# A change to a kernel

A Trainium2 kernel in raw Bass. Each change is traced through the code before it is run; then its result is given, and at the end why.

## The inputs

The reference program's inputs, by name, type and shape:

~~~text
L0_attn_hidden_states: float32 [8, 512, 128]
L0_attn_W_in: float32 [128, 256]
L0_attn_W_xproj: float32 [128, 40]
L0_attn_W_dt: float32 [8, 128]
L0_attn_b_dt: float32 [128]
L0_attn_A_log: float32 [128, 16]
L0_attn_D: float32 [128]
L0_attn_W_out: float32 [256, 128]
L0_attn_K_x: float32 [128, 1, 4]
L0_attn_b_x: float32 [128]
L0_attn_K_z: float32 [128, 1, 4]
L0_attn_b_z: float32 [128]
L0_ffn_router_w: float32 [16, 128]
L0_ffn_bias: float32 [16]
L0_ffn_gate_w: float32 [16, 128, 128]
L0_ffn_up_w: float32 [16, 128, 128]
L0_ffn_down_w: float32 [16, 128, 128]
L0_ffn_sh_gate_w: float32 [128, 256]
L0_ffn_sh_up_w: float32 [128, 256]
L0_ffn_sh_down_w: float32 [256, 128]
~~~

## The kernel

This version passes the check below. Parts that the changes do not touch are left out, as marked.

~~~python
# ... lines 1 to 6 stand in the diff
ALU = mybir.AluOpType
ACT = mybir.ActivationFunctionType
AX = mybir.AxisListType
P = 128
D = 128
BATCH, SEQ = 8, 512
TT = SEQ // P
E, NSH = 16, 2
NE = E + NSH
# ... lines 16 to 19 left out
NS, RANK, TAPS = 16, 8, 4
# ... lines 21 to 24 left out
PAIRS = NS // 2
ALL_PAIRS = BATCH * PAIRS
RING = 4
SUM_LAG = 3
# ... lines 29 to 31 left out
def need(eng, sem, n):
    if n > 0:
        eng.wait_ge(sem, n)
class Steps:
    def __init__(self, eng, sem, base):
        self.eng, self.sem, self.base, self.n = eng, sem, base, 0
# ... lines 38 to 40 left out
    def settle(self):
        need(self.eng, self.sem, self.base + self.n)
def program(nc, x_in, w_in, w_xproj, w_dt, b_dt, a_log, d_skip, w_out, k_x, b_x, k_z, b_z,
            router_w, route_bias, gate_w, up_w, down_w, sh_gate_w, sh_up_w, sh_down_w, out):
    ctx = ExitStack()
    with ctx:
        def sb(name, shape, dt=FP32):
            return ctx.enter_context(nc.sbuf_tensor(name, shape, dt))
# ... lines 49 to 64 left out
        before = sb("before", [P, GROUPS, GROUPS])
        same_tile = sb("same_tile", [P, 2 * TT, E])
        xt = sb("xt", [P, 2, SEQ])
        with nc.sbuf_tensor("states", [P, 2, 2, SEQ], FP32) as states:
            pass
        x_parts = sb("x_parts", [P, 2, 2, SEQ], F32R)
        x_hi, x_lo = x_parts[:, :, 0], x_parts[:, :, 1]
# ... lines 72 to 80 stand in the diff
        th = sb("th", [P, 2 * TT, E])
        score = sb("score", [P, 2 * TT, E])
        biased = sb("biased", [P, 2 * TT, E])
# ... lines 84 to 106 left out
        w_out_sb = sb("w_out_sb", [P, 2, D])
        b_x_sb = sb("b_x_sb", [P, 1])
        b_z_sb = sb("b_z_sb", [P, 1])
# ... lines 110 to 124 left out
        setup = Setup(nc, ctx, shared)
        norm = Norm(nc, ctx, shared)
        f1 = Ffn(nc, ctx, shared, 0, setup, norm, c_dram[0], None)
        mamba = Mamba(nc, ctx, shared, setup, norm, c2_dram, f1)
        f2 = Ffn(nc, ctx, shared, 1, setup, norm, c_dram[1], out)
        f1.after, f2.mamba = mamba, mamba
        with nc.Block() as block:
# ... lines 132 to 155 left out
            def _(ae):
                f1.act_front(ae)
                head = mamba.act_head(ae)
                for g, _ in enumerate(f1.act_blocks(ae)):
# ... lines 160 to 165 left out
                    if g in HEAD_ACT:
                        next(head)
                front = f2.act_front_pieces(ae)
# ... lines 169 to 174 stand in the diff
                        next(tail)
                f2.act_last(ae)
            @block.vector
            def _(dve):
# ... lines 179 to 181 left out
                for g, _ in enumerate(f1.dve_blocks(dve)):
                    if g in (3, 5):
                        setup.dve_low_part(dve, 3 if g == 3 else 4)
                    if g in HEAD_DVE:
                        next(head)
                front = f2.dve_front_pieces(dve)
# ... lines 188 to 194 stand in the diff
                tail = mamba.dve_tail(dve)
                for g, _ in enumerate(f2.dve_blocks(dve)):
# ... lines 197 to 200 left out
            def _(pe):
# ... lines 202 to 209 left out
                front = f2.pe_front_pieces(pe)
# ... lines 211 to 213 left out
                tail = mamba.pe_tail(pe)
                next(tail)
                for g, _ in enumerate(f2.pe_blocks(pe)):
# ... lines 217 to 230 stand in the diff
    SELECTS = 1 + PARTS
    def __init__(self, nc, ctx, m):
        self.nc, self.m = nc, m
        def sem(name):
            return ctx.enter_context(nc.semaphore(name))
        self.x_loaded = [sem("x_first"), sem("x_second"), sem("x_rest")]
        self.router_loaded, self.bias_loaded, self.small_loaded = (
            sem("router_loaded"), sem("bias_loaded"), sem("small_loaded"))
# ... lines 239 to 241 left out
        self.selector_done, self.edges = sem("selector_done"), sem("edges")
        self.hi_done, self.lo_pool, self.lo_dve = sem("hi_done"), sem("lo_pool"), sem("lo_dve")
        self.taps_done, self.xp_pe, self.xp_act = sem("taps_done"), sem("xp_pe"), sem("xp_act")
# ... lines 245 to 274 left out
        for dst, src in small:
# ... lines 276 to 314 left out
        for n, (a, _) in enumerate(self.CHUNKS):
# ... lines 316 to 360 left out
        dst, src = (m["w_xp_t"][:, :], misc[0:RANK, 0:P]) if step == 0 else (m["w_delta"][:, :], misc[:, 0:P])
# ... lines 362 to 370 left out
class Norm:
    ROW_STEPS = 2 * TT
    def __init__(self, nc, ctx, m):
        self.nc, self.m = nc, m
        def sem(name):
            return ctx.enter_context(nc.semaphore(f"norm_{name}"))
        self.step, self.mv_ready, self.var_ready, self.rstd_ready = (
            sem("step"), sem("mv_ready"), sem("var_ready"), sem("rstd_ready"))
        self.shift_ready, self.xn_ready, self.xt_ready = sem("shift_ready"), sem("xn_ready"), sem("xt_ready")
    def dve_stats(self, dve, r):
        nc, m = self.nc, self.m
        q, steps = r % 2, Steps(dve, self.step, r * TT)
        for t in range(TT):
            steps.do(nc.vector.bn_stats(m["stats"][:, q, t, :], m["x_sb"][:, r % BATCH, t, :]))
    def dve_aggregate(self, dve, r):
        nc, m = self.nc, self.m
        dve.wait_ge(self.step, (r + 1) * TT)
        for t in range(TT):
            last = nc.vector.bn_aggr(m["mean_var"][:, r % 2, t, :], m["stats"][:, r % 2, t, :])
        last.then_inc(self.mv_ready, 1)
    def pool_root(self, pool, r, rows):
# ... lines 392 to 397 stand in the diff
        nc.gpsimd.tensor_tensor(m["rstd"][:, q, :], m["var_eps"][:, q, :], m["minus_half"][:, q, :], ALU.pow
                                ).then_inc(self.rstd_ready, rows)
    def dve_shift(self, dve, r, rows):
        nc, m = self.nc, self.m
        q = slice(r % 2, r % 2 + rows)
        dve.wait_ge(self.rstd_ready, r + rows)
        nc.vector.scalar_tensor_tensor(m["shift"][:, q, :], m["mean_var"][:, q, :, 0], -1.0, m["rstd"][:, q, :],
                                       ALU.mult, ALU.mult).then_inc(self.shift_ready, rows)
    def act_apply(self, ae, r):
        nc, m = self.nc, self.m
        q = r % 2
        ae.wait_ge(self.shift_ready, r + 1)
        need(ae, self.xt_ready, r - 1)
        for t in range(TT):
            last = nc.scalar.activation(m["xn"][:, q, t, :], m["x_sb"][:, r % BATCH, t, :], ACT.Identity,
                                        scale=m["rstd"][:, q, t:t + 1], bias=m["shift"][:, q, t:t + 1])
        last.then_inc(self.xn_ready, 1)
    def pe_transpose(self, pe, r, dst):
        nc, m = self.nc, self.m
        pe.wait_ge(self.xn_ready, r + 1)
# ... lines 418 to 426 stand in the diff
        bank = m["bank"]
        self.h_bank, self.u_bank, self.s_bank = bank[0], bank[1], bank[2]
        self.acc, self.misc = bank[3][:, 0, :], bank[3][:, 1, :]
        self.misc_reader = None
        self.mamba = self.after = None
        def sem(name):
            return ctx.enter_context(nc.semaphore(f"f{p + 1}_{name}"))
# ... lines 434 to 437 left out
        self.acc_read, self.ot_ready, self.x_added = sem("acc_read"), sem("ot_ready"), sem("x_added")
        self.xt_copied, self.logits_ready, self.tanh_ready, self.score_ready = (
            sem("xt_copied"), sem("logits_ready"), sem("tanh_ready"), sem("score_ready"))
        self.x_hi_ready, self.x_lo_ready = sem("x_hi_ready"), sem("x_lo_ready")
        self.comb_ready, self.ct_ready, self.ct_copied, self.ct_stored = (
            sem("comb_ready"), sem("ct_ready"), sem("ct_copied"), sem("ct_stored"))
        self.c_loaded = [sem(f"c_loaded{n}") for n in range(C_SLOTS)]
# ... lines 445 to 462 stand in the diff
            for e in range(E):
                if self.mamba and r == 0 and e < C_SLOTS:
                    sp.wait_ge(self.mamba.mul_done, ALL_PAIRS - RING + e // 2 + 1)
# ... lines 466 to 493 left out
    def pool_blocks(self, pool):
        m = self.m
# ... lines 496 to 501 stand in the diff
                                             ALU.subtract).then_inc(self.lo_ready, 1)
                r, step = self.step_of(g)
                if step == 2:
# ... lines 505 to 508 left out
    def act_copy_xt(self, ae, r):
        nc, m = self.nc, self.m
        ae.wait_ge(self.norm.xt_ready, self.first + r + 1)
        need(ae, self.x_lo_ready, r - 1)
        nc.scalar.activation(m["xt"][:, r % 2], self.misc, ACT.Copy).then_inc(self.xt_copied, 1)
# ... lines 514 to 517 left out
    def act_scores(self, ae, r, rows):
        nc, m = self.nc, self.m
        b, tiles = self.rows_before(r), slice(TT * (r % 2), TT * (r % 2 + rows))
        flat = lambda v: v[:, tiles].rearrange("p t e -> p (t e)")
        ae.wait_ge(self.logits_ready, b + 1)
        nc.scalar.activation(flat(m["th"]), self.misc[:, 0:rows * TT * E], ACT.Tanh, scale=0.5
                             ).then_inc(self.tanh_ready, 1)
        ae.wait_ge(self.tanh_ready, b + 1)
        nc.scalar.activation(flat(m["score"]), flat(m["th"]), ACT.Copy, scale=0.5, bias=0.5
                             ).then_inc(self.score_ready, 1)
    def act_copy_ct(self, ae, r):
# ... lines 529 to 535 stand in the diff
        self.nc.scalar.activation(self.m["out_t"][:, :], self.acc, ACT.Copy, scale=0.5).then_inc(self.acc_read, 1)
    def act_front(self, ae):
        norm, setup = self.norm, self.setup
# ... lines 539 to 548 left out
    def act_front_pieces(self, ae):
        norm = self.norm
        norm.act_apply(ae, self.first)
        yield
        norm.act_apply(ae, self.first + 1)
# ... lines 554 to 563 stand in the diff
        yield
    def act_blocks(self, ae):
        nc, m, norm = self.nc, self.m, self.norm
        if self.p:
            nc.scalar.preload_act_table_set("silu_and_others")
        for i in range(BATCH):
            for k in range(NE):
# ... lines 571 to 584 left out
                for j in ([g - 1] if g else []) + ([g] if g == BLOCKS - 1 else []):
                    ae.wait_ge(self.act_ready, j + 1)
                    need(ae, self.down_done, j - LAG + 1)
                    nc.scalar.activation(m["act_hi"][:, j % LAG], m["act"][:, j % 2], ACT.Copy
# ... lines 589 to 613 stand in the diff
    def act_last(self, ae):
        self.act_read_acc(ae, BATCH - 1)
    def dve_route(self, dve, r, rows):
        nc, m = self.nc, self.m
        b, nt = self.rows_before(r), rows * TT
# ... lines 619 to 630 left out
        s.settle()
        b4, at = grouped(biased), 0
        for gap in range(1, EPG):
# ... lines 634 to 694 stand in the diff
        nc.vector.scalar_tensor_tensor(comb, picked, ROUTE_SCALE, total.unsqueeze(2).broadcast_to([P, nt, E]),
# ... lines 696 to 698 left out
    def dve_front(self, dve):
        norm, setup = self.norm, self.setup
# ... lines 701 to 707 left out
        for _ in self.dve_route(dve, 0, 1):
            pass
    def dve_front_pieces(self, dve):
        norm = self.norm
        for r in range(2):
            norm.dve_stats(dve, self.first + r)
            norm.dve_aggregate(dve, self.first + r)
# ... lines 715 to 723 stand in the diff
        self.nc.vector.tensor_tensor(m["x_sb"][:, i], m["x_sb"][:, i], src.rearrange("p (t d) -> p t d", t=TT),
                                     ALU.add).then_inc(self.x_added, 1)
    def dve_last(self, dve, src):
# ... lines 727 to 733 stand in the diff
                dve.wait_ge(self.sg_ready, g + 1)
# ... lines 735 to 745 left out
                                        ALU.mult).then_inc(self.act_ready, 1)
# ... lines 747 to 755 stand in the diff
                if step in (1, 2):
# ... lines 757 to 766 stand in the diff
            pe.wait_ge(*self.misc_reader)
        self.misc_reader = sem, n
    def pe_transpose_xn(self, pe, r):
        self.onto_misc(pe, self.xt_copied, r + 1)
        self.norm.pe_transpose(pe, self.first + r, self.misc)
    def pe_logits(self, pe, r, rows):
        nc, m = self.nc, self.m
        self.onto_misc(pe, self.tanh_ready, self.rows_before(r) + 1)
        pe.wait_ge(self.xt_copied, r + rows)
        for n in range(rows * TT):
            q, t = (r + n // TT) % 2, n % TT
            last = nc.tensor.matmul(self.misc[:, n * E:(n + 1) * E], m["xt"][:, q, t * P:(t + 1) * P],
                                    m["router_sb"][:, :], start=True, stop=True)
        last.then_inc(self.logits_ready, 1)
    def pe_transpose_comb(self, pe, r):
        nc, m = self.nc, self.m
        self.onto_misc(pe, self.ct_copied, r + 1)
        pe.wait_ge(self.comb_ready, self.rows_before(r) + 1)
        for t in range(TT):
            last = nc.tensor.transpose(self.misc[0:E, t * P:(t + 1) * P], m["comb"][:, TT * (r % 2) + t, :],
                                       m["ident"][:, :])
        last.then_inc(self.ct_ready, 1)
# ... lines 789 to 797 left out
        first, last = k == 0, k == NE - 1
# ... lines 799 to 819 left out
    def pe_front(self, pe):
        pe.wait_ge(self.setup.idents, 4)
        self.pe_transpose_xn(pe, 0)
        pe.wait_ge(self.setup.router_loaded, 16)
        self.pe_logits(pe, 0, 1)
# ... lines 825 to 838 stand in the diff
            for k in range(NE):
                g = i * NE + k
                if self.p == 0 and i == 0:
                    self.setup.pe_wait_parts(pe, k)
                if self.mamba and g == 0:
                    pe.wait_ge(self.mamba.scan_done, ALL_PAIRS - 1)
# ... lines 845 to 848 left out
                if self.mamba and g == 0:
                    pe.wait_ge(self.mamba.scan_done, ALL_PAIRS)
                need(pe, self.act_ready, g - 1)
# ... lines 852 to 875 stand in the diff
            self.pe_down(pe, j)
        self.onto_misc(pe, self.x_added, BATCH)
        self.pe_transpose_out(pe, BATCH - 1, self.misc)
# ... lines 879 to 885 stand in the diff
        self.b_bank = bank[0], bank[1]
        self.y_acc, self.misc = bank[2][:, 0, :], bank[2][:, 1, :]
        self.front = bank[3]
# ... lines 889 to 894 left out
        last = room[:, (RING + 2) * size:(RING + 2) * size + SEQ]
# ... lines 896 to 906 stand in the diff
        self.soft_act, self.soft_mul, self.du_ready = sem("soft_act"), sem("soft_mul"), sem("du_ready")
        self.b_ready, self.decay_ready, self.zeroed = sem("b_ready"), sem("decay_ready"), sem("zeroed")
        self.in_done, self.scan_done, self.mul_done, self.sum_done = (
            sem("in_done"), sem("scan_done"), sem("mul_done"), sem("sum_done"))
        self.y_ready, self.out_ready, self.x_added = sem("y_ready"), sem("out_ready"), sem("x_added")
# ... lines 912 to 931 left out
    def pool_low_rows(self, pool, r):
        pool.wait_ge(self.rows_copied, 2 * (r + 1))
        low = self.m["bc_parts"][0:2 * NS, r % 2, :]
        self.nc.gpsimd.tensor_tensor(low, self.bc_rows[0:2 * NS, :], low.bitcast(FP32),
                                     ALU.subtract).then_inc(self.parts_ready, 1)
    def pool_soft(self, pool, r):
# ... lines 938 to 945 stand in the diff
        count.settle()
# ... lines 947 to 951 left out
        yield
# ... lines 953 to 958 stand in the diff
        nc, m = self.nc, self.m
        for i in range(BATCH):
            softening = self.pool_soft(pool, i + 1)
# ... lines 962 to 995 stand in the diff
                             ).then_inc(self.rows_copied, 1)
        nc.scalar.activation(self.bc_rows[0:4 * NS, :], src[0:4 * NS, :], ACT.Copy).then_inc(self.rows_copied, 1)
    def act_soft(self, ae, r, src, then=None):
        nc, m = self.nc, self.m
        absolute, relu, e, factors = self.soft_bufs if r else self.first_bufs
# ... lines 1001 to 1003 left out
        s.do(nc.scalar.activation(absolute, src, ACT.Abs, bias=m["b_dt_sb"][:, 0:1]))
        s.do(nc.scalar.activation(relu, src, ACT.Relu, bias=m["b_dt_sb"][:, 0:1]))
# ... lines 1006 to 1008 left out
        s.do(nc.scalar.activation(e, absolute, ACT.Exp, scale=-1.0))
# ... lines 1010 to 1017 stand in the diff
        yield
        if r == 0:
            return
        for n, factor in enumerate(factors):
            scale = LOG1P_SCALE if n == len(factors) - 1 else 1.0
            s.do(nc.scalar.activation(factor, factor, ACT.Identity, scale=scale,
                                      bias=m["log_consts"][:, 2 * n + 1:2 * n + 2]))
        assert s.n == self.ACT_SOFT
        yield
    def act_decays(self, ae, g):
# ... lines 1028 to 1037 left out
    def act_copy_y(self, ae, i):
        ae.wait_ge(self.sum_done, (i + 1) * PAIRS)
        need(ae, self.out_ready, i)
        self.nc.scalar.activation(self.m["y_sb"][:, :], self.y_acc, ACT.Copy).then_inc(self.y_ready, 1)
    def act_head(self, ae):
        misc = self.f1.misc
        self.norm.act_apply(ae, BATCH)
        yield
        self.norm.act_apply(ae, BATCH + 1)
# ... lines 1047 to 1053 stand in the diff
        softening = self.act_soft(ae, 0, misc, "silu_and_others")
        next(softening)
        yield
# ... lines 1057 to 1094 stand in the diff
        yield
    def dve_head(self, dve):
        nc, m, norm = self.nc, self.m, self.norm
# ... lines 1098 to 1100 left out
        yield
        norm.dve_stats(dve, BATCH + 1)
# ... lines 1103 to 1108 stand in the diff
        dve.wait_ge(self.soft_act, self.SQUARES)
        for n, ((_, b), square) in enumerate(zip(LOG1P, squares)):
# ... lines 1111 to 1131 left out
    def dve_add(self, dve, i):
        m = self.m
        dve.wait_ge(self.out_ready, i + 1)
        self.nc.vector.tensor_tensor(m["x_sb"][:, i], m["x_sb"][:, i], self.misc.rearrange("p (t d) -> p t d", t=TT),
                                     ALU.add).then_inc(self.x_added, 1)
    def dve_pairs(self, dve):
        nc, norm = self.nc, self.norm
        flat = lambda v: v.rearrange("p s l -> p (s l)")
        self.dve_input(dve, 0)
        for i in range(BATCH):
            for n in range(PAIRS):
                g = i * PAIRS + n
                dve.wait_ge(self.decay_ready, 2 * g + 2)
                dve.wait_ge(self.in_done, g + 1)
                need(dve, self.sum_done, g - RING + 1)
# ... lines 1147 to 1162 stand in the diff
        yield
    def pe_conv(self, pe, r, h, taps, dst):
        nc, m = self.nc, self.m
        pe.wait_ge(self.xt_copied, r + 1)
        for k in taps:
            last = nc.tensor.matmul(dst, m["w_tap"][:, h, k, :], m["x_pad"][:, k:k + SEQ],
                                    start=(k == 0), stop=(k == TAPS - 1))
        if TAPS - 1 in taps:
            last.then_inc(self.conv_z if h else self.conv_x, 1)
# ... lines 1172 to 1197 left out
    def pe_add_states(self, pe, g):
        n = g % PAIRS
        pe.wait_ge(self.mul_done, g + 1)
        for s in range(2):
            last = self.nc.tensor.matmul(self.y_acc, self.m["ident"][:, :], self.state(g).rearrange(
                "p s l -> p s l")[:, s, :], start=False, stop=(n == PAIRS - 1 and s == 1), skip_group_check=True)
        last.then_inc(self.sum_done, 1)
# ... lines 1205 to 1240 stand in the diff
        pe.wait_ge(self.setup.selector_done, 1)
        pe.wait_ge(f1.sg_ready, BLOCKS)
        self.pe_spread(pe, 0)
        f1.pe_down(pe, BLOCKS - 2)
# ... lines 1245 to 1294 stand in the diff
            self.pe_add_states(pe, g)
            yield
# ... lines 1297 to 1324 left out
~~~

## The check

Each version is built for the chip and then run in the instruction-level simulator with its race detector on. The run must end, and the outputs must be finite and agree with the reference within bounds. A version can fail by a data race, a semaphore race, a deadlock, NaN or inf, wrong values, a read of memory that it has not written, or a refusal by the build. The simulator fills memory that was never written with NaN and refuses most reads of bytes that still belong to an earlier tile. The race detector takes semaphore waits and drains, with what follows from them, as order. Queue order serves between TensorE's matmuls and transposes, except in the row-tile case below; on another engine it does not order a compute instruction's write after an earlier compute instruction's read, whatever the distance. It also counts as data races, when nothing orders them, two engines on one PSUM bank and 32-partition quadrant, reads included; two matmuls from different row tiles of one tiling mode into one bank and quadrant; and two Pool instructions in which different Q7 cores both read or both write the same 16 partitions, the cores being counted from each operand's start partition. A wait on an engine's compute instruction covers its earlier compute instructions. Most reads of SBUF or PSUM bytes last written under another tensor's name are refused, padding included.

## Change 1, to the kernel above

~~~diff
--- before.py
+++ after.py
@@ -1,6 +1,7 @@
 import numpy as np
 import concourse.bass as bass
 from concourse import mybir
+from collections import namedtuple
 from contextlib import ExitStack
 FP32 = mybir.dt.float32
 F32R = mybir.dt.float32r
@@ -72,9 +73,11 @@
         sg = sb("sg", [P, 2, SEQ])
         act = sb("act", [P, 2, SEQ])
         act_hi = sb("act_hi", [P, LAG, SEQ], F32R)
+        with nc.sbuf_tensor("z_third", [P, SEQ], FP32) as z_third:
+            pass
         act_lo = sb("act_lo", [P, LAG, SEQ], F32R)
         out_t = sb("out_t", [P, SEQ])
-        c_rows = sb("c_rows", [E, 2, SEQ])
+        c_rows = sb("c_rows", [4 * NS, 2, SEQ])
         c_ring = sb("c_ring", [P, C_SLOTS, SEQ])
         c_dram = nc.dram_tensor("c_dram", (2, BATCH, E, SEQ), FP32, kind="Internal").ap()
         c2_dram = nc.dram_tensor("c2_dram", (BATCH, NS, SEQ), FP32, kind="Internal").ap()
@@ -169,6 +172,8 @@
                 for g, _ in enumerate(mamba.act_pairs(ae)):
                     if g in FRONT_ACT:
                         next(front)
+                for _ in front:
+                    pass
                 tail = mamba.act_tail(ae)
                 for g, _ in enumerate(f2.act_blocks(ae)):
                     if g == 1:
@@ -188,7 +193,7 @@
                 for g, _ in enumerate(mamba.dve_pairs(dve)):
                     if g == 1:
                         f1.dve_last(dve, mamba.y_acc)
-                    if g in FRONT_DVE:
+                    for _ in range(FRONT_DVE.get(g, 0)):
                         next(front)
                 for _ in front:
                     pass
@@ -217,14 +222,14 @@
                     if g < 3:
                         next(tail)
                 f2.pe_last(pe)
-HEAD_DVE = (109, 110, 112, 131, 132, 133, 134)
-HEAD_POOL = (111, 124)
-HEAD_ACT = (113, 114, 116, 120, 123, 126, 128, 129)
-HEAD_PE = (115, 117, 118, 119, 120, 122, 125, 133, 134, 135, 136)
-FRONT_DVE = (56, 57, 58, 60, 61, 62, 63)
-FRONT_POOL = (58, 62)
-FRONT_ACT = (58, 59, 60, 61, 62, 63)
-FRONT_PE = (59, 60, 61, 62)
+HEAD_DVE = (101, 102, 104, 126, 127, 129, 134, 135, 136, 137)
+HEAD_POOL = (103, 128, 130)
+HEAD_ACT = (105, 106, 109, 113, 117, 120, 124, 125, 128, 131, 132, 133, 135, 137)
+HEAD_PE = (108, 111, 112, 115, 116, 119, 122, 123, 127, 130, 133, 134)
+FRONT_DVE = {41: 1, 43: 1, 45: 1, 55: 2, 56: 2, 57: 2, 58: 2, 59: 2, 60: 2, 61: 1}
+FRONT_POOL = (44, 63)
+FRONT_ACT = (46, 49, 50, 52, 54, 62, 63)
+FRONT_PE = (49, 51, 53, 62)
 class Setup:
     CHUNKS = [(0, NSH), (NSH, 6), (6, 10), (10, 14), (14, NE)]
     POOL_CHUNKS = 3
@@ -392,6 +397,7 @@
         nc, m = self.nc, self.m
         q = slice(r % 2, r % 2 + rows)
         pool.wait_ge(self.mv_ready, r + rows)
+        need(pool, self.xn_ready, r - 2 + rows)
         nc.gpsimd.tensor_scalar(m["var_eps"][:, q, :], m["mean_var"][:, q, :, 1], EPS, None, ALU.add
                                 ).then_inc(self.var_ready, rows)
         pool.wait_ge(self.var_ready, r + rows)
@@ -418,9 +424,12 @@
         for t in range(TT):
             last = nc.tensor.transpose(dst[:, t * P:(t + 1) * P], m["xn"][:, r % 2, t, :], m["ident"][:, :])
         last.then_inc(self.xt_ready, 1)
+Prep = namedtuple("Prep", "apply turn copy logits scores route comb_turn comb_copy")
+SLOW = Prep((4, 6), (6, 9), (7, 10), 13, 14, {15 + n: 1 for n in range(13)}, (30, 32), (31, 33))
+QUICK = Prep((4, 5), (6, 8), (7, 9), 11, 12, {13 + n: 2 for n in range(7)}, (22, 24), (23, 25))
 class Ffn:
     ROUTE_STEPS = 30
-    PAIRED = {2: 9, 4: 45, 6: 81}
+    PAIRED = {2: 6, 4: 37, 6: 73}, {2: 1, 4: 37, 6: 73}
     def __init__(self, nc, ctx, m, p, setup, norm, c_dram, out):
         self.nc, self.m, self.p, self.setup, self.norm = nc, m, p, setup, norm
         self.c_dram, self.out, self.first = c_dram, out, p * 2 * BATCH
@@ -445,18 +454,22 @@
         self.route_step = sem("route_step")
         self.stored = sem("stored") if out is not None else None
     def step_of(self, g):
-        for r, at in self.PAIRED.items():
+        for r, at in reversed(self.PAIRED[self.p].items()):
             if at <= g < at + 2 * NE:
                 return r, g - at
         return None, None
+    def steps_of(self, r):
+        return QUICK if self.p == 0 and r == 2 else SLOW
     def rows_before(self, r):
+        if self.p:
+            return r // 2
         return r if r < 2 else 1 + r // 2
     def load_weights_of_rows(self, sp):
         m = self.m
         rows = None if self.out is None else self.out.rearrange("b (t p) d -> b p t d", p=P)
         def store_row(r):
             sp.wait_ge(self.ct_copied, r + 1)
-            sp.dma_start(self.c_dram[r], m["c_rows"][:, r % 2, :]).then_inc(self.ct_stored, 16)
+            sp.dma_start(self.c_dram[r], m["c_rows"][0:E, r % 2, :]).then_inc(self.ct_stored, 16)
         store_row(0)
         for r in range(BATCH):
             sp.wait_ge(self.ct_stored, 16 * (r + 1))
@@ -496,6 +509,8 @@
         for i in range(BATCH):
             for k in range(NE):
                 g = i * NE + k
+                if self.mamba and g == 0:
+                    pool.wait_ge(self.mamba.out_ready, BATCH - 2)
                 pool.wait_ge(self.hi_ready, g + 1)
                 self.nc.gpsimd.tensor_tensor(m["act_lo"][:, g % LAG], m["act"][:, g % 2],
                                              m["act_hi"][:, g % LAG].bitcast(FP32),
@@ -529,7 +544,7 @@
         nc, m = self.nc, self.m
         ae.wait_ge(self.ct_ready, r + 1)
         need(ae, self.ct_stored, 16 * (r - 1))
-        nc.scalar.activation(m["c_rows"][:, r % 2], self.misc[0:E, :], ACT.Copy).then_inc(self.ct_copied, 1)
+        nc.scalar.activation(m["c_rows"][0:E, r % 2], self.misc[0:E, :], ACT.Copy).then_inc(self.ct_copied, 1)
     def act_read_acc(self, ae, i):
         ae.wait_ge(self.down_done, (i + 1) * NE)
         need(ae, self.ot_ready, i)
@@ -554,10 +569,13 @@
         yield
         self.act_copy_xt(ae, 0)
         yield
-        self.act_scores(ae, 0, 1)
-        yield
         self.act_copy_xt(ae, 1)
-        self.act_scores(ae, 1, 1)
+        yield
+        self.act_scores(ae, 0, 2)
+        yield
+        ae.wait_ge(self.mamba.c_stored, 16 * BATCH)
+        ae.wait_ge(self.mamba.parts_ready, BATCH)
+        self.act_copy_ct(ae, 0)
         yield
         ae.wait_ge(self.mamba.sum_done, ALL_PAIRS - RING + 1)
         self.act_high_x(ae, 0)
@@ -589,25 +607,20 @@
                                          ).then_inc(self.hi_ready, 1)
                 if i and k == LAG - 1:
                     self.act_read_acc(ae, i - 1)
-                if g == 1:
+                if self.p == 0 and g == 2:
                     self.act_copy_ct(ae, 0)
-                if g == 10:
+                if g == (1 if self.p else 15):
                     self.act_copy_ct(ae, 1)
                 r, step = self.step_of(g)
-                if step == 4:
-                    norm.act_apply(ae, self.first + r)
-                if step == 5:
-                    norm.act_apply(ae, self.first + r + 1)
-                if step == 6:
-                    self.act_copy_xt(ae, r)
-                if step == 8:
-                    self.act_copy_xt(ae, r + 1)
-                if step == 10:
+                at = self.steps_of(r)
+                if step in at.apply:
+                    norm.act_apply(ae, self.first + r + at.apply.index(step))
+                if step in at.copy:
+                    self.act_copy_xt(ae, r + at.copy.index(step))
+                if step == at.scores:
                     self.act_scores(ae, r, 2)
-                if step == 21:
-                    self.act_copy_ct(ae, r)
-                if step == 23:
-                    self.act_copy_ct(ae, r + 1)
+                if step in at.comb_copy:
+                    self.act_copy_ct(ae, r + at.comb_copy.index(step))
                 if k == 6 and i + 1 < BATCH:
                     self.act_high_x(ae, i + 1)
                 yield
@@ -634,61 +647,66 @@
             n = EPG - gap
             s.do(nc.vector.tensor_tensor(pair_sum[:, :, at:at + n], b4[:, :, 0:n], b4[:, :, gap:EPG], ALU.add))
             at += n
-        s.settle()
-        yield
+        yield
+        s.settle()
         s.do(nc.vector.tensor_reduce(gs, pair_sum, AX.X, ALU.max))
         s.settle()
         other = g_score.unsqueeze(2).broadcast_to([P, nt, GROUPS, GROUPS])
         own = g_score.unsqueeze(3).broadcast_to([P, nt, GROUPS, GROUPS])
         s.do(nc.vector.tensor_tensor(g_ge, other, own, ALU.is_ge))
         s.do(nc.vector.tensor_tensor(g_gt, other, own, ALU.is_gt))
+        yield
         s.settle()
         s.do(nc.vector.tensor_tensor(g_ge, g_ge, m["before"][:].unsqueeze(1).broadcast_to([P, nt, GROUPS, GROUPS]),
                                      ALU.mult))
         s.settle()
-        yield
         s.do(nc.vector.tensor_tensor(g_ge, g_ge, g_gt, ALU.max))
+        yield
         s.settle()
         s.do(nc.vector.tensor_reduce(g_rank, g_ge.rearrange("p t g h -> p (t g) h"), AX.X, ALU.add))
         s.settle()
         s.do(nc.vector.tensor_scalar(g_in, g_rank, float(TOP_GROUPS), None, ALU.is_lt))
-        s.settle()
-        yield
+        yield
+        s.settle()
         g_in_e = g_in.unsqueeze(2).broadcast_to([P, nt * GROUPS, EPG])
         s.do(nc.vector.tensor_tensor(grouped(masked), grouped(biased), g_in_e, ALU.mult))
         s.settle()
         s.do(nc.vector.scalar_tensor_tensor(grouped(masked), g_in_e, -1.0, grouped(masked), ALU.add, ALU.add))
-        s.settle()
-        yield
+        yield
+        s.settle()
         for t in range(nt):
             last = nc.vector.max(top8[:, t, :], masked[:, t, :])
+            if t == TT - 1 and nt > TT:
+                yield
         s.do(last)
-        s.settle()
-        yield
+        yield
+        s.settle()
         fourth = top8[:, :, TOP_EXPERTS - 1:TOP_EXPERTS].broadcast_to([P, nt, E])
         s.do(nc.vector.tensor_tensor(above, masked, fourth, ALU.is_gt))
         s.do(nc.vector.tensor_tensor(tied, masked, fourth, ALU.is_equal))
+        yield
         s.settle()
         s.do(nc.vector.tensor_reduce(n_above, above, AX.X, ALU.add))
         s.do(nc.vector.tensor_tensor_scan(flat(tie_at), flat(m["same_tile"][:, 0:nt]), flat(tied), 0.0,
                                           ALU.mult, ALU.add))
-        s.settle()
-        yield
+        yield
+        s.settle()
         s.do(nc.vector.tensor_tensor(tie_at, tie_at, n_above.unsqueeze(2).broadcast_to([P, nt, E]), ALU.add))
         s.settle()
         s.do(nc.vector.scalar_tensor_tensor(flat(picked), flat(tie_at), float(TOP_EXPERTS), flat(tied),
                                             ALU.is_le, ALU.mult))
+        yield
         s.settle()
         s.do(nc.vector.tensor_tensor(picked, picked, above, ALU.add))
         s.settle()
-        yield
         s.do(nc.vector.tensor_tensor(picked, picked, score, ALU.mult))
+        yield
         s.settle()
         s.do(nc.vector.tensor_reduce(total, picked, AX.X, ALU.add))
         s.settle()
         s.do(nc.vector.tensor_scalar(total, total, 1e-20, None, ALU.add))
-        s.settle()
-        yield
+        yield
+        s.settle()
         s.do(nc.vector.reciprocal(total, total))
         s.settle()
         need(dve, self.ct_ready, r + rows - 2)
@@ -715,9 +733,7 @@
             yield
         norm.dve_shift(dve, self.first, 2)
         yield
-        for n, _ in enumerate(self.dve_route(dve, 0, 1)):
-            if n % 2:
-                yield
+        yield from self.dve_route(dve, 0, 2)
     def dve_add(self, dve, i, src):
         m = self.m
         dve.wait_ge(self.ot_ready, i + 1)
@@ -727,7 +743,7 @@
         self.dve_add(dve, BATCH - 1, src)
     def dve_blocks(self, dve):
         nc, m, norm = self.nc, self.m, self.norm
-        routing = self.dve_route(dve, 1, 1)
+        routing = self.dve_route(dve, 1, 1) if self.p == 0 else None
         for i in range(BATCH):
             for k in range(NE):
                 g, e = i * NE + k, k - NSH
@@ -747,9 +763,9 @@
                 r, step = self.step_of(g)
                 if i and k == 6:
                     self.dve_add(dve, i - 1, self.misc)
-                if g < 9:
-                    next(routing)
-                if g == 8 and self.p == 0:
+                if self.p == 0 and g < 13:
+                    next(routing, None)
+                if g == 6 and self.p == 0:
                     self.setup.wait_row(dve, 2)
                 if step in (0, 1):
                     norm.dve_stats(dve, self.first + r + step)
@@ -757,10 +773,12 @@
                     norm.dve_aggregate(dve, self.first + r + step - 1)
                 if step == 3:
                     norm.dve_shift(dve, self.first + r, 2)
-                if step == 11:
-                    routing = self.dve_route(dve, r, 2)
-                if step is not None and 11 <= step < 20:
-                    next(routing)
+                if step is not None:
+                    route = self.steps_of(r).route
+                    if step == min(route):
+                        routing = self.dve_route(dve, r, 2)
+                    for _ in range(route.get(step, 0)):
+                        next(routing, None)
                 yield
     def onto_misc(self, pe, sem, n):
         if self.misc_reader:
@@ -825,14 +843,15 @@
         self.pe_transpose_xn(pe, 1)
         self.pe_logits(pe, 1, 1)
     def pe_front_pieces(self, pe):
-        pe.wait_ge(self.mamba.z_gated, BATCH)
+        mamba = self.mamba
+        pe.wait_ge(mamba.soft_act, mamba.SQUARES + (BATCH - 2) * mamba.ACT_SOFT + 2)
         self.pe_transpose_xn(pe, 0)
         yield
-        self.pe_logits(pe, 0, 1)
-        yield
         self.pe_transpose_xn(pe, 1)
         yield
-        self.pe_logits(pe, 1, 1)
+        self.pe_logits(pe, 0, 2)
+        yield
+        self.pe_transpose_comb(pe, 0)
         yield
     def pe_blocks(self, pe):
         for i in range(BATCH):
@@ -852,24 +871,21 @@
                 self.pe_product(pe, self.u_bank[:, g % 2], 1, g).then_inc(self.u_ready, 1)
                 if k >= LAG:
                     self.pe_down(pe, g - LAG)
-                if g == 1:
+                if self.p == 0 and g == 2:
                     self.pe_transpose_comb(pe, 0)
-                if g == 9:
+                if g == (1 if self.p else 14):
                     self.pe_transpose_comb(pe, 1)
                 if i and k == 5:
                     self.onto_misc(pe, self.x_added, i)
                     self.pe_transpose_out(pe, i - 1, self.misc)
                 r, step = self.step_of(g)
-                if step == 5:
-                    self.pe_transpose_xn(pe, r)
-                if step == 7:
-                    self.pe_transpose_xn(pe, r + 1)
-                if step == 9:
+                at = self.steps_of(r)
+                if step in at.turn:
+                    self.pe_transpose_xn(pe, r + at.turn.index(step))
+                if step == at.logits:
                     self.pe_logits(pe, r, 2)
-                if step == 20:
-                    self.pe_transpose_comb(pe, r)
-                if step == 22:
-                    self.pe_transpose_comb(pe, r + 1)
+                if step in at.comb_turn:
+                    self.pe_transpose_comb(pe, r + at.comb_turn.index(step))
                 yield
     def pe_last(self, pe):
         for j in range(BLOCKS - LAG, BLOCKS):
@@ -879,7 +895,7 @@
 class Mamba:
     ACT_SOFT, POOL_SOFT = 11, 5
     SQUARES = 7
-    SOFT_PIECES = (0, 0, 0, 0, 2, 2, 2, 0)
+    SOFT_PIECES = (0, 0, 0, 2, 2, 2, 0, 0)
     def __init__(self, nc, ctx, m, setup, norm, c_dram, f1):
         self.nc, self.m, self.setup, self.norm, self.c_dram, self.f1 = nc, m, setup, norm, c_dram, f1
         bank = m["bank"]
@@ -896,11 +912,12 @@
         self.soft_bufs = sg[:, 0], sg[:, 1], act[:, 0], (sg[:, 0], act[:, 1], m["out_t"][:, :], last)
         s, d = self.staged, self.decay
         self.first_bufs = s[:, 0, 0], s[:, 0, 1], s[:, 1, 0], (s[:, 0, 0], s[:, 1, 1], d[:, 3, 0], d[:, 3, 1])
-        self.bc_rows = m["xt"][:, 0, :]
+        self.bc_rows = m["c_rows"][:, 0, :]
+        self.z_rows = m["z"][:, 0], m["z"][:, 1], m["z_third"][:, :]
         def sem(name):
             return ctx.enter_context(nc.semaphore(f"mb_{name}"))
         self.xt_copied, self.conv_x, self.conv_z = sem("xt_copied"), sem("conv_x"), sem("conv_z")
-        self.u_gated, self.z_gated = sem("u_gated"), sem("z_gated")
+        self.u_gated, self.z_gated, self.raw_copied = sem("u_gated"), sem("z_gated"), sem("raw_copied")
         self.bc_ready, self.dt_ready = sem("bc_ready"), sem("dt_ready")
         self.rows_copied, self.parts_ready, self.c_stored = sem("rows_copied"), sem("parts_ready"), sem("c_stored")
         self.c_loaded = [sem(f"c_loaded{n}") for n in range(RING)]
@@ -938,8 +955,8 @@
         nc, m, q = self.nc, self.m, r % 2
         _, relu, e, factors = self.soft_bufs
         count = Steps(pool, self.soft_mul, r * self.POOL_SOFT)
-        pool.wait_ge(self.soft_act, self.SQUARES + r * self.ACT_SOFT)
-        for factor in factors:
+        for n, factor in enumerate(factors):
+            pool.wait_ge(self.soft_act, self.SQUARES + r * self.ACT_SOFT - len(factors) + n + 1)
             count.settle()
             count.do(nc.gpsimd.tensor_tensor(e, e, factor, ALU.mult))
             yield
@@ -953,6 +970,8 @@
     def pool_head(self, pool):
         self.norm.pool_root(pool, BATCH, 2)
         yield
+        self.norm.pool_root(pool, BATCH + 2, 2)
+        yield
         self.pool_low_rows(pool, 0)
         yield
     def pool_pairs(self, pool):
@@ -962,34 +981,48 @@
             for n in range(PAIRS):
                 g = i * PAIRS + n
                 if i + 1 < BATCH:
+                    if n == 1:
+                        self.pool_low_rows(pool, i + 1)
                     for _ in range(self.SOFT_PIECES[n]):
                         next(softening)
-                    if n == 3:
-                        self.pool_low_rows(pool, i + 1)
+                if n == 2 and i % 2 and i + 3 < BATCH:
+                    self.norm.pool_root(pool, BATCH + i + 3, 2)
                 pool.wait_ge(self.c_loaded[n % RING], 16 * (g // RING + 1))
                 pool.wait_ge(self.scan_done, g + 1)
                 nc.gpsimd.tensor_tensor(self.state(g), self.state(g), m["c_ring"][:, 2 * (n % RING):2 * (n % RING) + 2],
                                         ALU.mult).then_inc(self.mul_done, 1)
-                if n == 3 and i % 2 == 0 and i + 2 < BATCH:
-                    self.norm.pool_root(pool, BATCH + i + 2, 2)
                 yield
     def act_copy_xt(self, ae, r, src):
         ae.wait_ge(self.norm.xt_ready, BATCH + r + 1)
         need(ae, self.conv_z, r)
         self.nc.scalar.activation(self.m["x_pad"][:, 1:SEQ + 1], src, ACT.Copy).then_inc(self.xt_copied, 1)
-    def act_gelu_u(self, ae, r, src, then):
+    def act_raw(self, ae, r, h, src):
+        ae.wait_ge(self.conv_z if h else self.conv_x, r + 1)
+        dst = self.z_rows[r] if h else self.m["u"][:, r]
+        self.nc.scalar.activation(dst, src, ACT.Copy).then_inc(self.raw_copied, 1)
+    def act_gelu_first_u(self, ae):
+        m = self.m
+        ae.wait_ge(self.raw_copied, 3)
+        self.nc.scalar.activation(m["u"][:], m["u"][:], ACT.Gelu, bias=m["b_x_sb"][:, 0:1]).then_inc(self.u_gated, 2)
+        self.nc.scalar.preload_act_table_set("silu_and_others")
+    def act_gelus(self, ae, r):
         nc, m = self.nc, self.m
         ae.wait_ge(self.conv_x, r + 1)
-        nc.scalar.activation(m["u"][:, r % 2], src, ACT.Gelu, bias=m["b_x_sb"][:, 0:1]).then_inc(self.u_gated, 1)
-        nc.scalar.preload_act_table_set(then)
-    def act_gelu_z(self, ae, r, src):
-        nc, m = self.nc, self.m
+        nc.scalar.activation(m["u"][:, r % 2], self.front[:, 0, :], ACT.Gelu, bias=m["b_x_sb"][:, 0:1]
+                             ).then_inc(self.u_gated, 1)
+        if r == 2:
+            ae.wait_ge(self.raw_copied, 4)
+            for z in self.z_rows[0:2]:
+                nc.scalar.activation(z, z, ACT.Gelu, bias=m["b_z_sb"][:, 0:1]).then_inc(self.z_gated, 1)
         ae.wait_ge(self.conv_z, r + 1)
-        nc.scalar.activation(m["z"][:, r % 2], src, ACT.Gelu, bias=m["b_z_sb"][:, 0:1]).then_inc(self.z_gated, 1)
+        nc.scalar.activation(self.z_rows[r % 3], self.front[:, 1, :], ACT.Gelu, bias=m["b_z_sb"][:, 0:1]
+                             ).then_inc(self.z_gated, 1)
         nc.scalar.preload_act_table_set("exp_and_others")
     def act_parts(self, ae, r, src):
         nc, m = self.nc, self.m
         ae.wait_ge(self.bc_ready, r + 1)
+        if r == 0:
+            ae.wait_ge(self.f1.ct_stored, 16 * BATCH)
         need(ae, self.parts_ready, r)
         need(ae, self.c_stored, 16 * r)
         nc.scalar.activation(m["bc_parts"][0:4 * NS, r % 2, :], src[0:4 * NS, :], ACT.Copy
@@ -1010,8 +1043,8 @@
         if then:
             self.setup.act_decay_rates(ae)
             nc.scalar.preload_act_table_set(then)
-        s.settle()
-        yield
+        yield
+        s.settle()
         for n, factor in enumerate(factors):
             s.do(nc.scalar.activation(factor, e, ACT.Square, bias=m["log_consts"][:, 2 * n:2 * n + 1]))
         s.settle()
@@ -1047,7 +1080,15 @@
         yield
         self.act_copy_xt(ae, 0, misc)
         yield
-        self.act_gelu_u(ae, 0, misc, "silu_and_others")
+        self.act_raw(ae, 0, 0, misc)
+        yield
+        self.act_raw(ae, 0, 1, misc)
+        yield
+        self.act_copy_xt(ae, 1, misc)
+        yield
+        self.act_raw(ae, 1, 0, misc)
+        yield
+        self.act_gelu_first_u(ae)
         yield
         self.act_parts(ae, 0, misc)
         yield
@@ -1057,38 +1098,37 @@
         next(softening)
         yield
         next(softening)
+        yield
+        self.act_raw(ae, 1, 1, misc)
+        yield
+        self.norm.act_apply(ae, BATCH + 2)
         yield
     def act_pairs(self, ae):
         self.setup.nc.scalar.preload_act_table_set("exp_and_others")
         ae.wait_ge(self.setup.a_step, 3)
         self.act_decays(ae, 0)
         self.f1.act_last(ae)
-        self.act_copy_xt(ae, 1, self.misc)
+        self.act_copy_xt(ae, 2, self.misc)
+        self.act_decays(ae, 1)
         for i in range(BATCH):
             softening = self.act_soft(ae, i + 1, self.front[:, 1, :])
-            late = 1 if i == 0 else 0
             for n in range(PAIRS):
                 g = i * PAIRS + n
-                if i and n == SUM_LAG:
+                if g + 2 < ALL_PAIRS:
+                    self.act_decays(ae, g + 2)
+                if n == 0 and i + 1 < BATCH:
+                    self.act_parts(ae, i + 1, self.front[:, 0, :])
+                    next(softening)
+                if n in (1, 2) and i + 1 < BATCH:
+                    next(softening)
+                if n == 3 and i:
                     self.act_copy_y(ae, i - 1)
-                if g + 1 < ALL_PAIRS:
-                    self.act_decays(ae, g + 1)
-                if i == 0 and n == 0:
-                    self.act_gelu_z(ae, 0, self.f1.misc)
-                if i + 1 < BATCH:
-                    if n == 1 + late:
-                        self.act_gelu_u(ae, i + 1, self.front[:, 0, :], "exp_and_others")
-                    if n == 2 + late:
-                        self.act_parts(ae, i + 1, self.front[:, 0, :])
-                    if 2 + late <= n < 5 + late:
-                        next(softening)
-                    if n == 7:
-                        need(ae, self.out_ready, i)
-                        self.act_gelu_z(ae, i + 1, self.front[:, 1, :])
-                if i + 2 < BATCH and n == 5:
-                    self.norm.act_apply(ae, BATCH + i + 2)
-                if i + 2 < BATCH and n == 7:
-                    self.act_copy_xt(ae, i + 2, self.misc)
+                if n == 4 and i + 3 < BATCH:
+                    self.norm.act_apply(ae, BATCH + i + 3)
+                if n == 7 and i + 3 < BATCH:
+                    self.act_copy_xt(ae, i + 3, self.misc)
+                if n == 7 and i + 2 < BATCH:
+                    self.act_gelus(ae, i + 2)
                 yield
     def act_tail(self, ae):
         self.act_copy_y(ae, BATCH - 1)
@@ -1103,6 +1143,14 @@
         norm.dve_aggregate(dve, BATCH + 1)
         yield
         norm.dve_shift(dve, BATCH, 2)
+        yield
+        norm.dve_stats(dve, BATCH + 2)
+        norm.dve_aggregate(dve, BATCH + 2)
+        yield
+        norm.dve_stats(dve, BATCH + 3)
+        norm.dve_aggregate(dve, BATCH + 3)
+        yield
+        norm.dve_shift(dve, BATCH + 2, 2)
         yield
         _, relu, e, squares = self.first_bufs
         count = Steps(dve, self.soft_mul, 0)
@@ -1147,16 +1195,16 @@
                 nc.vector.tensor_tensor_scan(flat(self.state(g)), flat(self.decay[:, g % RING]),
                                              flat(self.b_bank[g % 2][:]), 0.0, ALU.mult, ALU.add
                                              ).then_inc(self.scan_done, 1)
-                if i % 2 == 0 and i + 2 < BATCH:
-                    if n in (1, 2):
-                        norm.dve_stats(dve, BATCH + i + n + 1)
-                        norm.dve_aggregate(dve, BATCH + i + n + 1)
-                    if n == 4:
-                        norm.dve_shift(dve, BATCH + i + 2, 2)
-                if i and n == 6:
-                    self.dve_add(dve, i - 1)
                 if g + 1 < ALL_PAIRS:
                     self.dve_input(dve, g + 1)
+                if i % 2 and i + 3 < BATCH:
+                    if n in (0, 1):
+                        norm.dve_stats(dve, BATCH + i + 3 + n)
+                        norm.dve_aggregate(dve, BATCH + i + 3 + n)
+                    if n == 3:
+                        norm.dve_shift(dve, BATCH + i + 3, 2)
+                if i and n == 5:
+                    self.dve_add(dve, i - 1)
                 yield
     def dve_tail(self, dve):
         self.dve_add(dve, BATCH - 1)
@@ -1205,36 +1253,40 @@
     def pe_project_out(self, pe, i, tiles):
         nc, m = self.nc, self.m
         pe.wait_ge(self.y_ready, i + 1)
+        pe.wait_ge(self.z_gated, i + 1)
         for t in tiles:
             cols = slice(t * P, (t + 1) * P)
             nc.tensor.matmul(self.misc[:, cols], m["y_sb"][:, cols], m["w_out_sb"][:, 0, :], start=True, stop=False)
-            last = nc.tensor.matmul(self.misc[:, cols], m["z"][:, i % 2, cols], m["w_out_sb"][:, 1, :], start=False,
+            last = nc.tensor.matmul(self.misc[:, cols], self.z_rows[i % 3][:, cols], m["w_out_sb"][:, 1, :], start=False,
                                     stop=True)
         if TT - 1 in tiles:
             last.then_inc(self.out_ready, 1)
+    def pe_first_conv(self, pe, r, h):
+        self.f1.onto_misc(pe, self.raw_copied, 2 * r + h + 1)
+        self.pe_conv(pe, r, h, [0, 1], self.f1.misc)
+        yield
+        self.pe_conv(pe, r, h, [2, 3], self.f1.misc)
+        yield
     def pe_head(self, pe):
         f1, misc = self.f1, self.f1.misc
         f1.onto_misc(pe, self.xt_copied, 1)
         self.norm.pe_transpose(pe, BATCH, misc)
         yield
-        for k in range(TAPS):
-            if k == 0:
-                pe.wait_ge(self.setup.taps_done, 2 * TAPS)
-                pe.wait_ge(self.setup.edges, 3)
-                f1.onto_misc(pe, self.u_gated, 1)
-            self.pe_conv(pe, 0, 0, [k], misc)
-            yield
+        pe.wait_ge(self.setup.taps_done, 2 * TAPS)
+        pe.wait_ge(self.setup.edges, 3)
+        yield from self.pe_first_conv(pe, 0, 0)
+        yield from self.pe_first_conv(pe, 0, 1)
+        f1.onto_misc(pe, self.xt_copied, 2)
+        self.norm.pe_transpose(pe, BATCH + 1, misc)
+        yield
+        yield from self.pe_first_conv(pe, 1, 0)
         f1.onto_misc(pe, self.rows_copied, 2)
         self.pe_bc(pe, 0, misc)
         yield
         f1.onto_misc(pe, self.soft_act, 2)
         self.pe_delta(pe, 0, misc)
         yield
-        for k in range(TAPS):
-            if k == 0:
-                f1.onto_misc(pe, self.z_gated, 1)
-            self.pe_conv(pe, 0, 1, [k], misc)
-            yield
+        yield from self.pe_first_conv(pe, 1, 1)
     def pe_between(self, pe):
         f1 = self.f1
         f1.pe_down(pe, BLOCKS - 3)
@@ -1245,50 +1297,45 @@
         f1.pe_down(pe, BLOCKS - 1)
         pe.wait_ge(f1.act_ready, BLOCKS)
         pe.wait_ge(f1.w_done, BATCH * E)
-        self.norm.pe_transpose(pe, BATCH + 1, self.misc)
+        self.norm.pe_transpose(pe, BATCH + 2, self.misc)
         f1.pe_transpose_out(pe, BATCH - 1, self.y_acc)
     def pe_pairs(self, pe):
         front = self.front
         for i in range(BATCH):
-            more, late = i + 1 < BATCH, 1 if i == 0 else 0
             for n in range(PAIRS):
                 g = i * PAIRS + n
                 if g + 1 < ALL_PAIRS:
                     self.pe_spread(pe, g + 1)
-                if more and n == late:
-                    pe.wait_ge(self.rows_copied, 2 * (i + 1))
-                    if i == 0:
-                        pe.wait_ge(self.f1.acc_read, BATCH)
-                    self.pe_conv(pe, i + 1, 0, [0, 1], front[:, 0, :])
-                if more and n == 1 + late:
-                    self.pe_conv(pe, i + 1, 0, [3], front[:, 0, :])
                 if n == SUM_LAG:
                     self.pe_skip_term(pe, i)
                 if g >= SUM_LAG:
                     self.pe_add_states(pe, g - SUM_LAG)
-                if more and n == late:
-                    self.pe_conv(pe, i + 1, 0, [2], front[:, 0, :])
-                if more and n == 2 + late:
+                if n == 0 and i + 1 < BATCH:
+                    if i == 0:
+                        pe.wait_ge(self.f1.acc_read, BATCH)
+                        pe.wait_ge(self.raw_copied, 4)
                     self.pe_bc(pe, i + 1, front[:, 0, :])
-                    pe.wait_ge(self.z_gated, i + 1)
+                    need(pe, self.z_gated, i + 2 if i else 0)
                     self.pe_delta(pe, i + 1, front[:, 1, :])
-                if i and n == 4:
-                    if i + 1 < BATCH:
-                        pe.wait_ge(self.xt_copied, i + 2)
-                    self.pe_project_out(pe, i - 1, [0, 1])
-                if i and n == 5:
-                    self.pe_project_out(pe, i - 1, [2, 3])
-                if more and n == 5:
-                    pe.wait_ge(self.soft_act, self.SQUARES + i * self.ACT_SOFT + 2)
-                    self.pe_conv(pe, i + 1, 1, [0], front[:, 1, :])
-                if more and n == 6:
-                    self.pe_conv(pe, i + 1, 1, [1, 2], front[:, 1, :])
-                if more and n == 7:
-                    self.pe_conv(pe, i + 1, 1, [3], front[:, 1, :])
-                if i + 2 < BATCH and n == 7:
+                if i + 2 < BATCH:
+                    if n == 1:
+                        pe.wait_ge(self.rows_copied, 2 * (i + 2))
+                        self.pe_conv(pe, i + 2, 0, [0, 1], front[:, 0, :])
+                    if n == 2:
+                        self.pe_conv(pe, i + 2, 0, [2, 3], front[:, 0, :])
+                    if n == 3:
+                        pe.wait_ge(self.soft_act, self.SQUARES + i * self.ACT_SOFT + 2)
+                        self.pe_conv(pe, i + 2, 1, [0], front[:, 1, :])
+                    if n == 5:
+                        self.pe_conv(pe, i + 2, 1, [1, 2], front[:, 1, :])
+                    if n == 6:
+                        self.pe_conv(pe, i + 2, 1, [3], front[:, 1, :])
+                if n == 4 and i:
+                    need(pe, self.xt_copied, min(i + 3, BATCH))
+                    self.pe_project_out(pe, i - 1, range(TT))
+                if n == 6 and i + 3 < BATCH:
                     need(pe, self.x_added, i)
-                    need(pe, self.xt_copied, i + 2)
-                    self.norm.pe_transpose(pe, BATCH + i + 2, self.misc)
+                    self.norm.pe_transpose(pe, BATCH + i + 3, self.misc)
                 yield
     def pe_tail(self, pe):
         for g in range(ALL_PAIRS - SUM_LAG, ALL_PAIRS):
~~~

### Trace

1. The hunks, in order.
- Import of `namedtuple`.
- `z_third` is freed at once, so `act_lo` takes its bytes. `c_rows` grows to 64 partitions.
- ACT drains `front`; DVE takes `FRONT_DVE.get(g, 0)` pieces per pair.
- New HEAD and FRONT block tables.
- `pool_root` gains a wait on `xn_ready`.
- `SLOW` and `QUICK` step tables, `PAIRED` per pass, `rows_before` is `r // 2` for f2.
- `c_rows[0:E]` slices in the store and the copy.
- f2's Pool waits `out_ready >= 6` at g = 0.
- The f2 front routes rows 0 and 1 together on ACT, DVE and PE.
- `act_blocks`, `dve_blocks`, `pe_blocks`: the users of `misc` move to new blocks.
- `dve_route`: yields move before `settle`.
- Mamba: `bc_rows` moves into `c_rows`, three z rows, semaphore `raw_copied`, convolutions one row further ahead, decays two pairs ahead.

2. Do the generator counts fit the tables?
- `act_head`: apply, apply, copy, raw, raw, copy, raw, gelu, parts, three softs, raw, apply make 14. `HEAD_ACT` has 14.
- `pe_head`: 1+2+2+1+2+1+1+2 = 12, as in `HEAD_PE`.
- `dve_head` grows by 3, from 7 to 10. `pool_head` has 3. The f2 front has 7 ACT and 4 PE pieces.
- Old `dve_route` took 9 `next` calls with 8 printed yields, so one yield sits at its end. The new one has 12 printed yields for two rows plus that one, 13. `FRONT_DVE` sums to 3 + 13.
No HEAD or FRONT table runs a generator dry.

3. Is `z_third` read under the wrong name or raced? The first write is `act_gelus(2)`, after `wait_ge(self.conv_z, 3)`. That PE instruction follows `pe_down(BLOCKS - 1)`, the last f1 reader of `act_lo`. The reads are `pe_project_out` for i = 2 and 5, behind `z_gated >= i + 1`. f2's first write of `act_lo` waits `out_ready >= 6`, which is projection 5. Both hand-overs are ordered. How `z_third` enters `m` is in lines left out.

4. `c_rows` as `bc_rows`. `act_parts(0)` waits `f1.ct_stored >= 128` before writing partitions 0:64. f1's last `act_copy_ct` is at g = 73 + 33 = 106, before block 128; the point of the row 7 store is left out. In the other direction, f2's `act_copy_ct(0)` waits `c_stored >= 128` and `parts_ready >= 8`. Bytes per partition are unchanged, so there is no space sum.

5. The new `xn_ready` wait, `r - 2 + rows`. r = 2 needs 2 (front). r = 8 at block 103 needs 8 (applies at 77, 79). r = 10 at 128 needs 10 (105, 106). r = 12 at i = 1 needs 12, with row 11 applied at i = 0, n = 4. r = 16 at pair 44 needs 16, with row 15 applied at pair 36. Each count is reachable when asked for.

6. The `misc` chain in f1. `onto_misc` makes each new PE writer wait for the previous writer's reader. With `PAIRED[0] = {2: 6, ...}` and `QUICK` for r = 2:
- g = 2: PE `pe_transpose_comb(0)` waits `tanh_ready >= 2` from the front. ACT copies at the end of its block 2, `ct_copied` = 1. DVE block 2 is the first routed expert (e = 0), and neither PE block 2 (`act_ready >= 1`) nor ACT block 2 (`act_ready >= 2`) needs it.
- g = 6: `wait_row(dve, 2)` stands before the stats of step 0.
- g = 10, 11: ACT applies rows 2 and 3.
- g = 12 (step 6): `pe_transpose_xn(2)` waits `ct_copied >= 1`, met. ACT copies at g = 13, `xt_copied` = 3.
- g = 14: `g == (1 if self.p else 14)` issues `pe_transpose_comb(1)`. It waits `xt_copied >= 3`, met, and `comb_ready >= 2`, met since the 12 route pieces end at g = 11. It sets `misc_reader = (ct_copied, 2)`.
- Still g = 14: `step_of(14)` gives r = 2, step 8, and `QUICK.turn = (6, 8)`. So `pe_transpose_xn(3)` follows in the same block, and its `onto_misc` waits `ct_copied >= 2`.

7. Who raises `ct_copied` to 2? Only `act_copy_ct(ae, 1)`, under `g == (1 if self.p else 15)`, near the end of ACT block 15. PE therefore stops inside block 14 until ACT has passed the start of block 15. Does that start need PE block 15? The printed part does not: `act_hi` for j = 14 waits `act_ready >= 15` and `down_done >= 15 - LAG`, both fed from PE block 14. The gate activation is in lines 571 to 584 and the gate product in 845 to 848, both left out. The printed lines around them place both at index g. DVE block g waits `sg_ready >= g + 1`. The lagged loop with its catch-up `[g] if g == BLOCKS - 1` covers `act_hi` alone, and that catch-up needs `sg_ready = BLOCKS` from within the last ACT block. PE waits `pe_wait_parts(pe, k)` for expert k at the top of block k, and `scan_done` for the `h_bank` at g = 0, just before those lines. On that reading ACT block 15 waits for the gate product of block 15, which PE issues after the wait in block 14. The cycle is PE 14 → `ct_copied` 2 → ACT 15 → gate product 15 → PE 15. It holds on every schedule.

8. The other `misc` users, for the same pattern.
- f1, r = 4: PE at 41 (out), 43, 46, 50, 59, 67, 69; readers at 42, 44, 47, 51, 60, 68, 70.
- r = 6: 77, 79, 82, 86, 95, 103, 105. No two share a block.
- Head: 108, 111–112, 113, 115–116, 119, 122–123, 127, 130, 131, 133–134. At 113 PE waits `raw_copied >= 1` from ACT 113, and at 131 `soft_act >= 2` from ACT 131. Both are same-block waits after PE has issued that block's products. No writer falls inside a two-piece convolution.
- f2: 1, 7, 10, 14, 23, 31, 33.
Block 14 of f1 is the only place where PE waits on a later ACT block.

9. Mamba pairs, briefly. `act_gelus(i + 2)` overwrites `u[:, i % 2]` at n = 7. For i ≤ 4 `act_copy_xt(i + 3)` first waits for the PE transpose of n = 6, which covers `pe_skip_term` at n = 3. For i = 5 the cover would come through `act_decays`, whose waits are left out. `decay[:, 3]` is rewritten at g = 1, after `act_copy_xt(2)`, whose transpose follows `f1.act_ready >= BLOCKS` and so the DVE head. These places lie after block 14.

10. Weighing. Steps 2 to 5 show no ground for a refusal, and step 6 shows no unordered access before block 14. The cycle of step 7 is met early in f1 and does not depend on timing. It rests on ACT block 15 reading the gate product of PE block 15, which the printed waits indicate but do not show. The possible race on `u` at i = 5 ranks below it and would not be reached. The forecast is a deadlock at f1's block 14.

Verdict before the run: it deadlocks (chance of passing: 8 in 100).

### Result

The version deadlocked.

~~~text
DeadlockException: Deadlock detected!
simulate(): machine quiescent with 17 timeline(s) still parked — deadlock:
  core 0 I-113: parked on SemWait { wait: SyncWait { sync_type: semaphore, id: 150, ant_name: Some("f1_ct_copied"), wait_mode: sem_ge_imm, wait_value: Some(2), wait_reg: None }, receive_overhead_ns: 0 }
  core 0 I-1980: parked on SemWait { wait: SyncWait { sync_type: semaphore, id: 131, ant_name: Some("f1_h_ready"), wait_mode: sem_ge_imm, wait_value: Some(16), wait_reg: None }, receive_overhead_ns: 4 }
  core 0 I-4663: parked on SemWait { wait: SyncWait { sync_type: semaphore, id: 133, ant_name: Some("f1_sg_ready"), wait_mode: sem_ge_imm, wait_value: Some(16), wait_reg: None }, receive_overhead_ns: 11 }
  core 0 I-7976: parked on SemWait { wait: SyncWait { sync_type: semaphore, id: 150, ant_name: Some("f1_ct_copied"), wait_mode: sem_ge_imm, wait_value: Some(2), wait_reg: None }, receive_overhead_ns: 12 }
  core 0 I-881: parked on SemWait { wait: SyncWait { sync_type: semaphore, id: 136, ant_name: Some("f1_hi_ready"), wait_mode: sem_ge_imm, wait_value: Some(15), wait_reg: None }, receive_overhead_ns: 35 }
[cut]
~~~

## Trying a fix

Step 7 found it: PE and the row 1 store both wait `f1_ct_copied` >= 2 (I-7976, I-113), ACT waits `f1_h_ready` >= 16, DVE `f1_sg_ready` >= 16, Pool `f1_hi_ready` >= 15. `QUICK` put `pe_transpose_xn(3)` in block 14. The list is cut.

~~~diff
--- before.py
+++ after.py
@@ -427,5 +427,5 @@
 Prep = namedtuple("Prep", "apply turn copy logits scores route comb_turn comb_copy")
 SLOW = Prep((4, 6), (6, 9), (7, 10), 13, 14, {15 + n: 1 for n in range(13)}, (30, 32), (31, 33))
-QUICK = Prep((4, 5), (6, 8), (7, 9), 11, 12, {13 + n: 2 for n in range(7)}, (22, 24), (23, 25))
+QUICK = Prep((4, 5), (6, 9), (7, 10), 11, 12, {13 + n: 2 for n in range(7)}, (22, 24), (23, 25))
 class Ffn:
     ROUTE_STEPS = 30
~~~

`pe_transpose_xn(3)` moves to PE block 15, after the gate product that ACT block 15 needs, so `act_copy_ct(1)` can release it. ACT copies row 3 in block 16, before the logits of block 17, which wait for four copies. Semaphore totals, piece counts and space stay the same. The main risk is a fault in the head or the Mamba pairs that the deadlock hid, such as a missing order on `u` or `c_rows` in left-out lines. Chance of passing: 77 in 100.

The patched version passed the check.

The run confirms that moving row 3's transpose to block 15 removes the cycle and that no second fault was hidden behind it; the patched version was not run on a chip. The patch cures the fault. It gives up one block of `QUICK`'s lead for that transpose and its copy. PE block 15 now waits for ACT block 15. Which engine each instruction number belongs to was a guess, since the message names none.

## Why change 1 failed

The rule comes from the code: `onto_misc` makes each new PE writer of `misc` wait for the previous writer's reader, so that reader must not depend on PE work issued after the wait. Before the change, `pe_transpose_comb(pe, 1)` at 9 had its reader at 10, four blocks before the next writer at 14.

A chip would hang too (not run): the Trainium skill, "Debugging Trainium Hangs", lists unsatisfiable semaphore waits as a cause of hangs.

The trace in hindsight. Steps 6 and 7 decided it, and both hold.

Step 7 inferred from left-out lines that ACT block 15 waits for the gate product of PE block 15; the parked wait on `f1_h_ready` bears this out. Step 2 (the last yield of `dve_route`) and steps 3, 4 and 9 also rested on left-out lines. Step 8 omitted, among others, f1's `misc` writers at 17, 23, 28 and 30, each of these read one block later.

The lines behind the doubt on `u` at i = 5 stand unchanged in the patched version, where the race detector did not object.

To carry over. When block tables for the users of one shared PSUM buffer are shifted, list each PE writer with the block of the previous writer's reader. A reader placed in a later block than the next writer deadlocks if it comes after a wait for a product that PE issues only after that writer.
